# A change to a kernel

A Trainium2 kernel in raw Bass. Each change is traced through the code before it is run; then its result is given, and at the end why.

## The inputs

The reference program's inputs, by name, type and shape:

~~~text
x: float32 [8, 128, 512]
itok_B_3_7: int32 [8]
itok_Bx16_0_63: int32 [8, 16]
itok_B_207_1644: int32 [8]
L0_cond_A: float32 [8, 512, 16]
L0_cond_B: float32 [8, 16, 512]
L0_attn_weight_qkv: float32 [6144, 512]
L0_attn_weight_proj: float32 [512, 4096]
L0_cond2_Wq: float32 [4096, 512]
L0_cond2_Wk: float32 [1024, 512]
L0_cond2_Wv: float32 [1024, 512]
L0_cond2_Wo: float32 [512, 4096]
L0_cond2_q_norm_w: float32 [128]
L0_cond2_k_norm_w: float32 [128]
L0_cond2_k_cache: float32 [64, 32, 8, 128]
L0_cond2_v_cache: float32 [64, 32, 8, 128]
L0_ffn_W_base: float32 [512, 512]
L0_ffn_b_base: float32 [512]
L0_ffn_W_gate: float32 [8, 512]
L0_ffn_A: float32 [8, 16, 512]
L0_ffn_B: float32 [8, 512, 16]
~~~

## The kernel

This version passes the check below. Parts that the changes do not touch are left out, as marked.

~~~python
from contextlib import ExitStack
import numpy as np
import concourse.bass as bass
from concourse import mybir
F32 = mybir.dt.float32
F32R = mybir.dt.float32r
BF16 = mybir.dt.bfloat16
I32 = mybir.dt.int32
U32 = mybir.dt.uint32
ALU = mybir.AluOpType
ACT = mybir.ActivationFunctionType
AX = mybir.AxisListType
P = 128
N = 8
HID = 512
NC_ = HID // P
R = 16
G = 8
# ... lines 19 to 21 left out
CACHED = 512
KC = CACHED // P
KEYS = CACHED + P
E = 8
SCALE = float(1.0 / np.sqrt(128.0))
EPS_RMS = 1e-6
NEG = -3.0e38
MASKED = -1.0e30
QW = HG * P
PW = QW + 2 * P
# ... lines 32 to 36 left out
def block_program(nc, x, ids_adapter, table_pages, cache_len, lora_a, lora_b, w_qkv, w_proj, wq, wk, wv, wo,
# ... lines 38 to 41 left out
    with ctx:
        def at(name, shape, dt, kb):
            return nc.alloc_sbuf_tensor_at(name, shape, dt, offset=base0 + int(kb * KB))
# ... lines 45 to 51 stand in the diff
        prod = at("prod", [P, 2, HG, P], F32, 28)
        xin = at("xin", [P, N, HID], F32, 32)
        folded = at("folded", [P, 5, P], F32, 48)
# ... lines 55 to 61 stand in the diff
        z = at("z", [P, Z_TILES, P], F32, 108)
        st = at("st", [P, HG, 2, HID], F32R, 118)
        score = at("score", [P, N, HG, N], F32, 134)
        soft = at("soft", [P, N, HG, N], F32, 135)
# ... lines 66 to 77 stand in the diff
        sin_t = at("sin_t", [P, N, 64], F32, 104)
        cos_t = at("cos_t", [P, N, 64], F32, 106)
        maskall = at("maskall", [P, N, CACHED], BF16, 184)
        freqs = at("freqs", [P, 64], F32, 180)
        qn_b = at("qn_b", [P, P], F32, 180.25)
        kn_b = at("kn_b", [P, P], F32, 180.75)
        pages = at("pages", [P, N * 16], I32, 181.25)
        rmax = at("rmax", [P, N * HG], F32, 181.75)
        rden = at("rden", [P, N * HG], F32, 181.875)
        tabs = at("tabs", [P, N, 4, P], F32, 184)
        keyidx = at("keyidx", [P, CACHED], F32, 202.5)
        minus_w = at("minus_w", [P, 2, 64], F32, 204.5)
# ... lines 90 to 133 left out
        before = at("before", [P, E, E], F32, 182)
        ident = at("ident", [P, P], F32, 205)
        zl = at("zl", [P, N, R], F32, 205.5)
        SM = 206.0
        blockmask = at("blockmask", [P, N], F32, SM)
        pos = at("pos", [P, N], F32, SM + 0.03125)
# ... lines 140 to 146 stand in the diff
        qs = at("qs", [P, 2, HG], F32, SM + 0.375)
        mn = at("mn", [P, HG], F32, SM + 0.40625)
        den = at("den", [P, HG], F32, SM + 0.4375)
        rd = at("rd", [P, HG], F32, SM + 0.46875)
        halfs = at("halfs", [P, HG + 1], F32, SM + 0.5)
        idx_a = at("idx_a", [P, N * KC], I32, SM + 0.53125)
        idx_b = at("idx_b", [P, N * KC], I32, SM + 0.65625)
        slot8 = at("slot8", [P, 1], I32, SM + 0.78125)
        kvown = at("kvown", [P, 2, P], F32, SM + 0.8125)
        ps_a = ctx.enter_context(nc.psum_tensor("ps_a", [P, 2 * HID], F32))
        ps_b = ctx.enter_context(nc.psum_tensor("ps_b", [P, 2 * HID], F32))
        ps_t = [ctx.enter_context(nc.psum_tensor(f"ps_t{i}", [P, HID], F32)) for i in range(2)]
        ps_q = ctx.enter_context(nc.psum_tensor("ps_q", [P, HID], F32))
        ps_o = ctx.enter_context(nc.psum_tensor("ps_o", [P, HID], F32))
        ps_s = [ps_a, ps_b]
        HALF = KEYS // 2
        ps_k = ps_b[:, HID + HALF:HID + HALF + P]
        x2_d = nc.dram_tensor("x2_scratch", [N, P, HID], F32, kind="Internal").ap()
# ... lines 165 to 177 stand in the diff
        bmask_ok = sem("bmask_ok")
# ... lines 179 to 187 stand in the diff
        zT_done = sem("zT_done")
        zl_full = sem("zl_full")
        zl_done = sem("zl_done")
        tb = sem("tb")
        sin_ok = sem("sin_ok")
        tab_out = sem("tab_out")
        idx_ok = sem("idx_ok")
        wq_in = [sem(f"wq_in{i}") for i in range(2)]
        tab_ok = sem("tab_ok")
        minus_ok = sem("minus_ok")
        mask_ok = sem("mask_ok")
        wp_in = [sem(f"wp_in{i}") for i in range(2)]
        w_turned = sem("w_turned")
        w_full = sem("w_full")
        w_done = sem("w_done")
# ... lines 203 to 205 left out
        fold_full = sem("fold_full")
# ... lines 207 to 258 left out
        smx0 = sem("smx0")
# ... lines 260 to 297 left out
        PRO = HG + 2
# ... lines 299 to 305 left out
        PER_G = sum(len(groups_of(n, False)) for n in range(N))
# ... lines 307 to 313 left out
        def base_bank(n):
            return (ps_q[:, :], ps_a[:, 0:HID], ps_a[:, HID:2 * HID])[n % 3]
        def hw_bank(n):
# ... lines 317 to 323 stand in the diff
                  [(G, m) for m in T_LAST])
        def t_pos(i, name):
            return T_RING.index((i, name))
        def t_freed(i, name):
# ... lines 328 to 333 stand in the diff
                return zt_lo, 5 * (i - 1) + j + 1
# ... lines 335 to 337 left out
        def s_bank(pos):
            return ps_o if pos % 2 == 0 else ps_q
# ... lines 340 to 371 left out
            eng.sem_inc(waits_alone, 1)
# ... lines 373 to 398 stand in the diff
            def load_tables(n, par):
                sp.dma_start(tab[:, par, :, :].rearrange("p a d -> p (a d)"), tab_d[n]).then_inc(tab_in[par], 16)
                sp.dma_start(mask[:, par, 0:CACHED], mask_d[n]).then_inc(tab_in[par], 16)
            def load_wtile(g, t, slot):
                if t < HG:
                    src = wq[bass.ds(g * QW + t * P, P), :]
# ... lines 405 to 411 left out
            def scatter(g, h):
                sp.wait_ge(fo_lo, HG * g + h + 1)
                for tp in range(4):
                    sp.dma_start(fv[g % 2][2 * R * h:2 * R * h + 2 * R, tp, :, :].rearrange("p a m -> p (a m)"
                                                                                          ).bitcast(F32),
# ... lines 417 to 445 stand in the diff
            for s in range(N):
                sp.wait_ge(out2_done, N * (G - 1) + s + 1)
                sp.dma_start(x2_d[s], xin[:, s, :]).then_inc(x2_out[s % 2], 16)
            def step(g, n, last):
                J = g * N + n
                base = g * PER_G + PRO
                if g == 0 and n == 0:
                    wait_alone(sp, t_full, base)
                    load_wtile(g + 1, 0, 0)
                    load_wtile(g + 1, 1, 1)
                for name in groups_of(n, last):
                    if name[0] == "W" and int(name[1:]) + 2 < TILES_W:
                        t = int(name[1:])
                        wait_alone(sp, t_full, base + t_index(n, name, last)[0] + 1)
                        load_wtile(g + 1, t + 2, t % 2)
                    elif name[0] == "W" and g + 2 < G:
                        t = int(name[1:])
                        wait_alone(sp, t_full, base + t_index(n, name, last)[0] + 1)
# ... lines 464 to 496 left out
        def _(pool):
            pool.memset(ident[:], 0.0).then_inc(ident_ok, 1)
# ... lines 499 to 511 stand in the diff
            pool.iota(keyidx[:], pattern=[[1, CACHED]], base=0, channel_multiplier=0,
                      allow_small_or_imprecise_dtypes=True).then_inc(iota_ok, 1)
            pool.iota(slot8[:], pattern=[[0, 1]], base=0, channel_multiplier=8).then_inc(iota_ok, 1)
            pool.wait_ge(bmask_ok, 1)
            pool.affine_select(out=blockmask[:], in_=blockmask[:], compare_op=ALU.is_ge, fill=0.0, base=0,
                               pattern=[[-R, N]], channel_multiplier=1).then_inc(bmask_ok, 1)
            pool.wait_ge(bmask_ok, 2)
            pool.affine_select(out=blockmask[:], in_=blockmask[:], compare_op=ALU.is_ge, fill=0.0, base=R - 1,
# ... lines 520 to 526 stand in the diff
                rows = slice(PAGE * q, PAGE * q + PAGE)
                pool.tensor_scalar(idx_a[rows, :], pages[rows, :].rearrange("p (m q) -> p m q", q=4)[:, :, q],
                                   float(PAGE * G), float(-PAGE * G * q), ALU.mult, ALU.add).then_inc(idx_ok, 1)
            pool.wait_ge(idx_ok, 4)
            pool.tensor_tensor(idx_a[:], idx_a[:], slot8[:].broadcast_to([P, N * KC]), ALU.add).then_inc(idx_ok, 1)
            pool.wait_ge(idx_ok, 5)
            def gather(rows_d, raw, arrived, idx, n, par, chunks=range(KC)):
                for c in chunks:
                    k = n * KC + c
# ... lines 536 to 556 stand in the diff
                    if g == 0:
                        pool.wait_ge(zl_done, 1)
                    else:
                        pool.wait_ge(zt_full, 5 * g)
                for tp in range(s // 2 + 1):
                    pr = pairs_p[:, s, tp, :, :].unsqueeze(3).broadcast_to([P, HG, 2, R])
                    zz = zl[:, 2 * tp:2 * tp + 2, :].unsqueeze(1).broadcast_to([P, HG, 2, R])
                    out = z[:, Z_FIRST[s] + tp, :].rearrange("p (h t r) -> p h t r", h=HG, r=R)
                    ins = pool.tensor_tensor(out, pr, zz, ALU.mult)
                ins.then_inc(z_done, 1)
# ... lines 567 to 572 stand in the diff
                    gather(k_rows, kraw, kg_in, idx_a, g - 3, g - 3)
                if g in (5, 6):
                    gather(v_rows, vraw, vg_in, idx_a, g - 5, g - 5)
            def stats_k(J, par):
                wait_alone(pool, sq_done, J + 1)
                pool.tensor_scalar(ms[:, par, HG:], ss[:, par, HG:], 1.0 / P, EPS_RMS, ALU.mult, ALU.add
# ... lines 579 to 581 left out
            def stats_q(J, par):
# ... lines 583 to 588 left out
                pool.tensor_scalar(qs[:, par, :], rs[:, par, 0:HG], -SCALE, None, ALU.mult).then_inc(st_done, 1)
            stats_k(0, 0)
            stats_q(0, 0)
            def step(g, n, last):
# ... lines 593 to 595 left out
                if n == 0 and not last:
                    pool.tensor_scalar(idx_b[:], idx_a[:], 1.0, None, ALU.add).then_inc(ix_ok, 1)
# ... lines 598 to 641 left out
            pool.affine_select(out=before[:], in_=before[:], compare_op=ALU.is_gt, fill=0.0, base=0,
                               pattern=[[1, E], [-1, E]], channel_multiplier=0).then_inc(bias_ok, 1)
            pool.wait_ge(bias_in, 16)
            for n in range(N):
                pool.wait_ge(x2r_in[n % 2], 16 * (n // 2 + 1))
                pool.tensor_tensor(x2r[:, n % 2, :], x2r[:, n % 2, :], bias_b[:], ALU.add).then_inc(x2b, 1)
# ... lines 648 to 650 left out
            return pe.matmul(o, l_hi, r_hi, start=False, stop=stop)
# ... lines 652 to 664 stand in the diff
                    freed, count = t_freed(*T_RING[pos - 2])
                    pe.wait_ge(freed, count)
                for c, src in enumerate(srcs):
                    mm = pe.transpose(ps_t[pos % 2][:, c * P:(c + 1) * P], src, ident[:])
                return mm
            def w_group(t):
# ... lines 671 to 676 stand in the diff
                ring(g, f"P{h}", [wpraw[g % 2][:, ot, h * P:(h + 1) * P] for ot in range(NC_)]).then_inc(p_full, 1)
            def z_group(i, j):
                g = i - 1
                pe.wait_ge(z_done, N * g + Z_OF[4 * j + 3] + 1)
                ring(i, f"Z{j}", [z[:, 4 * j + c, :] for c in range(4)]).then_inc(zt_full, 1)
            def c_group(t):
                if t == 0:
                    pe.wait_ge(w0_in, 64)
                ring(G, f"C{t}", [wraw[:, t, c * P:(c + 1) * P] for c in range(NC_)]).then_inc(w0_full, 1)
# ... lines 686 to 699 stand in the diff
            def mix_product(g):
# ... lines 701 to 704 left out
                for h in range(HG):
                    mm = pe.matmul(o[:, h * P:(h + 1) * P], folded[:, h, :], folded[:, 4, :], start=True, stop=True)
                mm.then_inc(mix_full, 1)
# ... lines 708 to 725 left out
            def z_out(i, s):
# ... lines 727 to 733 left out
                for k in range(k0, k1 + 1):
                    tp = k - k0
                    mm = mm3(pe, o_bank(s), zT_hi[:, k, :], zT_lo[:, k, :], fv[g % 2][:, tp, 0, :],
                             fv[g % 2][:, tp, 1, :], k == k0, k == k1)
                mm.then_inc(out2_full, 1)
            def x2_transposes(s):
                pe.wait_ge(out2_done, N * (G - 1) + s + 1)
                if s >= 2:
                    pe.wait_ge(x2t_lo, s - 1)
# ... lines 743 to 760 stand in the diff
            for n in range(N):
# ... lines 762 to 768 stand in the diff
            fold(0, 4)
            fold(0, 5)
            p_group(0, 0)
# ... lines 772 to 789 stand in the diff
                for t in range(4):
# ... lines 791 to 823 left out
            def transposed(idx, bank, outs_ins):
                pe.wait_ge(t_lo, idx + 1)
                for o, i in outs_ins:
                    mm = pe.transpose(ps_t[bank][:, o * P:(o + 1) * P], i, ident[:])
                return mm.then_inc(t_full, 1)
# ... lines 829 to 834 left out
            def project_q(n, wpar, cs):
                for c in cs:
                    wh, wl = (w[:, bass.ds(wpar, 1), c, 0:QW].rearrange("p a m -> p (a m)") for w in (wa_hi, wa_lo))
                    mm = mm3(pe, ps_q[:, :], x2T_hi[:, c, n, :], x2T_lo[:, c, n, :], wh, wl, c == 0, c == NC_ - 1)
                if cs[-1] == NC_ - 1:
                    mm.then_inc(aq_full, 1)
            def w0_tail(t):
                transposed(t, t % 2, [(c, wpraw[0][:, t, c * P:(c + 1) * P]) for c in range(NC_)])
            def project_kv(n, wpar):
                for c in range(NC_):
                    wh, wl = (w[:, bass.ds(wpar, 1), c, QW:PW].rearrange("p a m -> p (a m)") for w in (wa_hi, wa_lo))
# ... lines 846 to 1028 left out
            def gate(n):
# ... lines 1030 to 1032 left out
                for c in range(NC_):
                    mm = mm3(pe, ps_b[:, (n % 2) * HID:(n % 2) * HID + P + E], x2T_hi[:, c, n, :],
                             x2T_lo[:, c, n, :], gaT_hi[:, c, :], gaT_lo[:, c, :], c == 0, c == NC_ - 1)
                mm.then_inc(g_full, 1)
            def base_product(n):
# ... lines 1038 to 1040 left out
                for c in range(NC_):
                    mm = mm3(pe, base_bank(n), x2T_hi[:, c, n, :],
# ... lines 1043 to 1085 left out
            hw_transpose(N - 1)
# ... lines 1087 to 1097 stand in the diff
                          ).then_inc(pages_in, 16)
            for n in range(N):
                act.wait_ge(xt_full, n + 1)
                act.activation(xT[:, :, n, :], ps_t[n % 2][:, :].rearrange("p (c b) -> p c b", c=NC_), ACT.Copy
                               ).then_inc(xt_act, 1)
            def ring(i, name):
                return ps_t[t_pos(i, name) % 2]
# ... lines 1105 to 1110 stand in the diff
                act.activation(wpT_hi[:, h, :], ring(g, f"P{h}")[:, :], ACT.Copy).then_inc(p_hi, 1)
            def z_copy(i, j):
                act.wait_ge(zt_full, 5 * (i - 1) + j + 1)
                if i == 1 and j == 0:
                    act.wait_ge(sin_ok, 2)
                act.activation(zT_hi[:, 4 * j:4 * j + 4, :].rearrange("p k m -> p (k m)"), ring(i, f"Z{j}")[:, :],
                               ACT.Copy).then_inc(zt_hi, 1)
            def c_copy(t):
                act.wait_ge(w0_full, t + 1)
                act.activation(w_dst(wa_hi, wo_hi, 0, t),
                               ring(G, f"C{t}")[:, :].rearrange("p (c m) -> p c m", c=NC_), ACT.Copy).then_inc(w0_hi, 1)
            def fold_copy(g):
                act.wait_ge(fold_full, g + 1)
                act.activation(folded[:, :, :].rearrange("p a m -> p (a m)"), ps_a[:, 0:5 * P], ACT.Copy
                               ).then_inc(fold_done, 1)
                act.activation(fvs_hi[:, :], ps_a[:, 5 * P:6 * P], ACT.Copy).then_inc(fvs_hi_ok, 1)
            def mix_copy(g):
                act.wait_ge(mix_full, g + 1)
                act.activation(mix[:, :, :].rearrange("p h m -> p (h m)"), s_bank(9 * g)[:, :], ACT.Copy
# ... lines 1130 to 1137 stand in the diff
            def soft_exp(g):
# ... lines 1139 to 1141 left out
            def x2_hi(s):
# ... lines 1143 to 1163 stand in the diff
                z_copy(i, 1)
# ... lines 1165 to 1188 left out
            def copy_hi(idx, bank, dst, width=HID):
# ... lines 1190 to 1193 left out
                act.activation(dst, src, ACT.Copy).then_inc(t_hi, 1)
# ... lines 1195 to 1202 left out
            def own_k_hi(J, par):
                act.wait_ge(kt_full, J + 1)
                act.activation(kT_hi[:, par, CACHED:KEYS], ps_k, ACT.Copy).then_inc(kt_hi, 1)
# ... lines 1206 to 1313 left out
            def hw_copy(n):
# ... lines 1315 to 1317 left out
                act.activation(hwT[:, n % 2, :], hw_bank(n), ACT.Copy).then_inc(ht_done, 1)
# ... lines 1319 to 1333 left out
            hw_copy(N - 2)
# ... lines 1335 to 1401 stand in the diff
            def products_s(g, s):
                w = R * (s + 1)
# ... lines 1404 to 1408 left out
                dve.tensor_tensor(prod[:, s % 2, :, 0:w], src, zz, ALU.mult).then_inc(y_done, 1)
            def sums_s(g, s):
# ... lines 1411 to 1413 left out
                dve.tensor_reduce(score[:, s, :, 0:s + 1],
                                  prod[:, s % 2, :, 0:R * (s + 1)].rearrange("p h (t r) -> p h t r", r=R),
                                  AX.X, ALU.add).then_inc(y_red, 1)
# ... lines 1417 to 1427 left out
            def soft_sum(g):
                dve.wait_ge(exp2, g + 1)
                dve.tensor_reduce(rden[:, :], soft_rows(), AX.X, ALU.add).then_inc(smx, 1)
# ... lines 1431 to 1435 left out
                rr = rden[:, :].rearrange("p (s h) -> p s h", h=HG).unsqueeze(3).broadcast_to([P, N, HG, 2])
                for tp in range(N // 2):
                    dve.tensor_tensor(pairs_p[:, :, tp, :, :], soft[:, :, :, 2 * tp:2 * tp + 2], rr, ALU.mult
                                      ).then_inc(prob, 1)
            def p_low(g, h):
                dve.wait_ge(p_hi, HG * g + h + 1)
# ... lines 1442 to 1447 stand in the diff
                                  hi.bitcast(F32), ALU.subtract).then_inc(zt_lo, 1)
            def c_low(t):
                dve.wait_ge(w0_hi, t + 1)
                dve.tensor_tensor(w_dst(wa_lo, wo_lo, 0, t),
                                  ring(G, f"C{t}")[:, :].rearrange("p (c m) -> p c m", c=NC_),
# ... lines 1453 to 1463 left out
            def x2_sum(i, s):
# ... lines 1465 to 1468 left out
                dve.tensor_tensor(xin[:, s, :], o_bank(s), xin[:, s, :], ALU.add).then_inc(out2_done, 1)
# ... lines 1470 to 1499 left out
            soft_sum(0)
# ... lines 1501 to 1509 stand in the diff
                p_low(i, 0)
# ... lines 1511 to 1821 left out
    for i, (shape, dtype) in enumerate(_OUTS):
# ... lines 1823 to 1828 left out
~~~

## The check

Each version is built for the chip and then run in the instruction-level simulator with its race detector on. The run must end, and the outputs must be finite and agree with the reference within bounds. A version can fail by a data race, a semaphore race, a deadlock, NaN or inf, wrong values, a read of memory that it has not written, or a refusal by the build. The simulator fills memory that was never written with NaN and refuses most reads of bytes that still belong to an earlier tile. The race detector takes semaphore waits and drains, with what follows from them, as order. Queue order serves between TensorE's matmuls and transposes, except in the row-tile case below; on another engine it does not order a compute instruction's write after an earlier compute instruction's read, whatever the distance. It also counts as data races, when nothing orders them, two engines on one PSUM bank and 32-partition quadrant, reads included; two matmuls from different row tiles of one tiling mode into one bank and quadrant; and two Pool instructions in which different Q7 cores both read or both write the same 16 partitions, the cores being counted from each operand's start partition. A wait on an engine's compute instruction covers its earlier compute instructions. Most reads of SBUF or PSUM bytes last written under another tensor's name are refused, padding included.

## Change 1, to the kernel above

~~~diff
--- before.py
+++ after.py
@@ -45,7 +45,8 @@
         def sem(name):
             return ctx.enter_context(nc.semaphore(name))
         wraw = at("wraw", [P, 6, HID], F32, 148)
-        wblk = [at("wblk", [P, NC_, 24, 32], F32, 148), at("wblk_second", [P, NC_, 24, 32], F32, 108)]
+        wblk = at("wblk", [P, NC_, 24, 32], F32, 148)
+        wraw1 = at("wraw1", [P, 6, HID], F32, 184)
         wpraw = [at("wpraw0", [P, HG, HID], F32, 172), at("wpraw1", [P, HG, HID], F32, 12)]
         wpT_hi = at("wpT_hi", [P, HG, HID], F32R, 20)
         wpT_lo = at("wpT_lo", [P, HG, HID], F32R, 160)
@@ -55,7 +56,7 @@
         fvs_hi = at("fvs_hi", [P, P], F32R, 51)
         fvs_lo = at("fvs_lo", [P, P], F32R, 51.5)
         mix = at("mix", [P, HG, P], F32, 52)
-        aall = at("aall", [P, N, NC_, R], F32, 54)
+        aall = at("aall", [P, NC_, P], F32, 54)
         fv = [at("fv0", [P, 4, 2, HID], F32R, 56), at("fv1", [P, 4, 2, HID], F32R, 72)]
         zT_hi = at("zT_hi", [P, Z_TILES, P], F32R, 88)
         zT_lo = at("zT_lo", [P, Z_TILES, P], F32R, 98)
@@ -66,12 +67,16 @@
         pairs_p = at("pairs_p", [P, N, N // 2, HG, 2], F32, 182)
         wT = [at("wT0", [P, NC_, 6 * P], F32, 136), at("wT1", [P, NC_, 6 * P], F32, 0)]
         zlT = at("zlT", [P, N, P], F32, 168)
-        adapt = at("adapt", [P, 1], I32, 183)
-        row16 = at("row16", [P, 1], I32, 183.03125)
-        rows_b = at("rows_b", [P, 1], I32, 183.0625)
+        ids_i = at("ids_i", [P, N], I32, 183)
+        ids_f = at("ids_f", [P, N], F32, 183.03125)
         xT = at("xT", [P, NC_, N, P], F32, 72)
-        bsel = at("bsel", [P, HID], F32, 88)
+        ball = at("ball", [P, HID], F32, 88)
         bselT = at("bselT", [P, NC_, P], F32, 90)
+        araw = at("araw", [P, N, NC_ * R], F32, 92)
+        araw_j = at("araw_j", [P, NC_, N, R], F32, 196)
+        aT = at("aT", [P, P, NC_], F32, 94)
+        choose = at("choose", [P, N, R], F32, 96)
+        row_less_rank = at("row_less_rank", [P, R], F32, 96.5)
         theta = at("theta", [P, N, 64], F32, 98)
         turns = at("turns", [P, N, 64], F32, 100)
         turns2 = at("turns2", [P, N, 64], F32, 102)
@@ -140,7 +145,6 @@
         len_i = at("len_i", [P, N], I32, SM + 0.0625)
         len_f = at("len_f", [P, N], F32, SM + 0.09375)
         tok = at("tok", [P, 1], F32, SM + 0.125)
-        id_sb = at("id_sb", [1, N], I32, SM + 0.15625)
         ss = at("ss", [P, 2, HG + 1], F32, SM + 0.1875)
         ms = at("ms", [P, 2, HG + 1], F32, SM + 0.25)
         rs = at("rs", [P, 2, HG + 1], F32, SM + 0.3125)
@@ -165,13 +169,14 @@
         tab_d = nc.dram_tensor("tab_scratch", [N, P, 4 * P], F32, kind="Internal").ap()
         mask_d = nc.dram_tensor("mask_scratch", [N, P, CACHED], BF16, kind="Internal").ap()
         freq_d = nc.inline_tensor(inverse_frequencies().reshape(1, 64), "rotary_freqs").ap()
-        row_d = nc.inline_tensor((np.arange(P, dtype=np.int32) % R).reshape(P, 1), "row_in_adapter").ap()
         b_rows = lora_b.rearrange("a r i -> (a r) i")
         k_rows = k_cache.rearrange("a s g d -> (a s g) d")
         v_rows = v_cache.rearrange("a s g d -> (a s g) d")
         x_in = [sem(f"x_in{i}") for i in range(N // 2)]
-        id_in = sem("id_in")
-        lora_in = sem("lora_in")
+        ids_in = sem("ids_in")
+        ball_in = sem("ball_in")
+        araw_in = sem("araw_in")
+        len_in = sem("len_in")
         small_in = sem("small_in")
         pages_in = sem("pages_in")
         ident_ok = sem("ident_ok")
@@ -179,9 +184,13 @@
         iota_ok = sem("iota_ok")
         xt_full = sem("xt_full")
         xt_act = sem("xt_act")
-        adapt_in = sem("adapt_in")
-        row_ok = sem("row_ok")
-        bsel_in = sem("bsel_in")
+        rank_ok = sem("rank_ok")
+        choose_ok = sem("choose_ok")
+        aj_ok = sem("aj_ok")
+        at_full = sem("at_full")
+        at_done = sem("at_done")
+        as_full = sem("as_full")
+        a_done = sem("a_done")
         bt_full = sem("bt_full")
         bt_done = sem("bt_done")
         zT_full = sem("zT_full")
@@ -317,7 +326,7 @@
             return ps_b[:, (n % 2) * HID + 2 * P:(n % 2) * HID + 3 * P]
         LATE_DMAS = 3 + E
         TB_ANGLES = 16
-        T_FIRST = ["W0", "W1", "W2", "W3", "W4", "W5", "P0", "P1", "P2", "P3"]
+        T_FIRST = ["W0", "W1", "W2", "W3", "W4", "W5", "P0", "P1", "V0", "V1", "P2", "V2", "P3", "V3", "V4", "V5"]
         T_BOTH = ["Z0", "Z1", "P0", "P1", "Z2", "P2", "P3", "Z3", "Z4"]
         T_LAST = ["C0", "C1", "C2", "C3", "C4", "Z0", "C5", "Z1", "Z2", "Z3", "Z4"]
         T_RING = ([(0, m) for m in T_FIRST] + [(i, m) for i in range(1, G) for m in T_BOTH] +
@@ -328,6 +337,8 @@
             kind, j = name[0], int(name[1])
             if kind == "W":
                 return w_done, j + 1
+            if kind == "V":
+                return w_done, 6 + j + 1
             if kind == "P":
                 return p_lo, HG * i + j + 1
             if kind == "Z":
@@ -373,26 +384,19 @@
         block = ctx.enter_context(nc.Block())
         @block.sync
         def _(sp):
-            sp.dma_start(id_sb[:], ids_adapter.rearrange("(o n) -> o n", o=1)).then_inc(id_in, 16)
             for n in range(0, N, 2):
                 sp.dma_start(xin[:, n:n + 2, :], x[n:n + 2].rearrange("n b i -> b n i")).then_inc(x_in[n // 2], 16)
             def load_w(g):
                 blocks = w_qkv[g * 6 * P:(g + 1) * 6 * P, :].rearrange("(k b) (c i a) -> i b c k a", b=32, c=NC_, i=4)
                 for i in range(4):
-                    sp.dma_start(wblk[1 if g == 1 else 0][32 * i:32 * i + 32, :, :, :],
-                                 blocks[i]).then_inc(wq_in[g % 2], 16)
+                    sp.dma_start(wblk[32 * i:32 * i + 32, :, :, :], blocks[i]).then_inc(wq_in[g % 2], 16)
             def load_wp(g):
                 sp.dma_start(wpraw[g % 2][:], w_proj[:, g * QW:(g + 1) * QW].rearrange("(t p) e -> p t e", p=P)
                              ).then_inc(wp_in[g % 2], 16)
+            sp.dma_start(araw[:], lora_a.rearrange("a (p j) r -> p a (j r)", j=NC_)).then_inc(araw_in, 16)
             sp.dma_start(wraw[:], w_qkv[0:6 * P, :].rearrange("(t p) o -> p t o", p=P)).then_inc(wq_in[0], 16)
-            sp.wait_ge(id_in, 16)
-            for n in range(N):
-                a_id = sp.value_load(id_sb[0:1, n:n + 1], min_val=0, max_val=7)
-                sp.dma_start(aall[:, n, :, :],
-                             lora_a[bass.ds(a_id, 1), :, :].rearrange("a (j p) r -> (a p) j r", j=NC_)
-                             ).then_inc(lora_in, 16)
             load_wp(0)
-            load_w(1)
+            sp.dma_start(wraw1[:], w_qkv[6 * P:12 * P, :].rearrange("(t p) o -> p t o", p=P)).then_inc(wq_in[1], 16)
             load_wp(1)
             sp.wait_ge(w_done, 6)
             load_w(2)
@@ -417,29 +421,29 @@
                                  st[2 * R * tp:2 * R * tp + 2 * R, h, :, :].rearrange("p a m -> p (a m)").bitcast(F32)
                                  ).then_inc(fv_in[g % 2], 16)
             for g in range(G):
-                if g == 0:
+                if g >= 1 and g + 2 < G:
+                    sp.wait_ge(w_turned, 4 * g)
+                    load_w(g + 2)
+                if g == 1:
                     sp.wait_ge(tab_ok, 8)
                     for n in range(N):
                         sp.dma_start(tab_d[n], tabs[:, n, :, :].rearrange("p a d -> p (a d)")).then_inc(tab_out, 16)
-                if g >= 1 and g + 2 < G:
-                    sp.wait_ge(w_turned, 4 * (g + 1))
-                    load_w(g + 2)
                 for h in range(HG):
                     scatter(g, h)
                 if g + 2 < G:
                     load_wp(g + 2)
-                if g == 0:
+                if g == 2:
                     for n in range(N):
                         sp.wait_ge(mask_ok, n + 1)
                         sp.dma_start(mask_d[n], maskall[:, n, :]).then_inc(tab_out, 16)
                 if g == G - 2:
-                    sp.wait_ge(w_turned, 4 * (G - 1))
+                    sp.wait_ge(w_turned, 4 * (G - 2))
                     sp.dma_start(wraw[:, 0:HG, :], wq[0:QW, :].rearrange("(t p) i -> p t i", p=P)
                                  ).then_inc(w0_in, 16)
                     sp.dma_start(wraw[:, HG, :], wk[0:P, :]).then_inc(w0_in, 16)
                     sp.dma_start(wraw[:, HG + 1, :], wv[0:P, :]).then_inc(w0_in, 16)
                     sp.dma_start(wpraw[0][:], wo[:, 0:QW].rearrange("(t p) e -> p t e", p=P)).then_inc(w0_in, 16)
-                if g == 1:
+                if g == 4:
                     sp.wait_ge(tab_out, 32 * N)
                     load_tables(0, 0)
                     load_tables(1, 1)
@@ -499,13 +503,8 @@
             pool.wait_ge(ident_ok, 1)
             pool.affine_select(out=ident[:], in_=ident[:], compare_op=ALU.not_equal, fill=1.0, base=0,
                                pattern=[[-1, P]], channel_multiplier=1).then_inc(ident_ok, 1)
-            pool.wait_ge(adapt_in, 32)
-            pool.tensor_scalar(rows_b[:], adapt[:], float(R), None, ALU.mult).then_inc(row_ok, 1)
-            pool.wait_ge(row_ok, 1)
-            pool.tensor_tensor(rows_b[:], rows_b[:], row16[:], ALU.add).then_inc(row_ok, 1)
-            pool.wait_ge(row_ok, 2)
-            pool.indirect_dma_start(bsel[:, :], None, b_rows,
-                                    bass.IndirectOffsetOnAxis(rows_b[:, 0:1].bitcast(U32), 0)).then_inc(bsel_in, 16)
+            pool.iota(row_less_rank[:], pattern=[[-1, R]], base=0, channel_multiplier=1,
+                      allow_small_or_imprecise_dtypes=True).then_inc(rank_ok, 1)
             pool.memset(blockmask[:], 1.0).then_inc(bmask_ok, 1)
             pool.iota(tok[:], pattern=[[0, 1]], base=0, channel_multiplier=1,
                       allow_small_or_imprecise_dtypes=True).then_inc(iota_ok, 1)
@@ -520,7 +519,9 @@
                                pattern=[[R, N]], channel_multiplier=-1).then_inc(bmask_ok, 1)
             pool.memset(halfs[:], -0.5).then_inc(iota_ok, 1)
             pool.memset(mask[:, :, CACHED:KEYS], 0.0).then_inc(iota_ok, 1)
-            pool.wait_ge(bsel_in, 16)
+            pool.wait_ge(araw_in, 16)
+            pool.tensor_copy(araw_j[:, :, :, :], araw[:, :, :].rearrange("p a (j r) -> p j a r", j=NC_)
+                             ).then_inc(aj_ok, 1)
             pool.wait_ge(pages_in, 16)
             pool.wait_ge(iota_ok, 5)
             for q in range(4):
@@ -536,21 +537,29 @@
                     pool.indirect_dma_start(raw[:, par, c, :], None, rows_d,
                                             bass.IndirectOffsetOnAxis(idx[:, k:k + 1].bitcast(U32), 0)
                                             ).then_inc(arrived[par], 16)
-            pool.wait_ge(sin_ok, 2)
-            pool.wait_ge(small_in, 64)
-            for which, w in ((0, qn_b), (2, kn_b)):
-                pool.tensor_scalar(minus_w[:, which // 2, :], w[:, 64:128], -1.0, None, ALU.mult).then_inc(minus_ok, 1)
-            pool.wait_ge(minus_ok, 2)
-            for which, w in ((0, qn_b), (2, kn_b)):
-                for half in range(2):
-                    wh = w[:, 64 * half:64 * half + 64].unsqueeze(1).broadcast_to([P, N, 64])
-                    pool.tensor_tensor(tabs[:, :, which, 64 * half:64 * half + 64], cos_t[:], wh, ALU.mult
+            def tables():
+                pool.wait_ge(w_done, 12)
+                pool.wait_ge(sin_ok, 2)
+                pool.wait_ge(small_in, 32)
+                for which, w in ((0, qn_b), (2, kn_b)):
+                    pool.tensor_scalar(minus_w[:, which // 2, :], w[:, 64:128], -1.0, None, ALU.mult).then_inc(minus_ok, 1)
+                pool.wait_ge(minus_ok, 2)
+                for which, w in ((0, qn_b), (2, kn_b)):
+                    for half in range(2):
+                        wh = w[:, 64 * half:64 * half + 64].unsqueeze(1).broadcast_to([P, N, 64])
+                        pool.tensor_tensor(tabs[:, :, which, 64 * half:64 * half + 64], cos_t[:], wh, ALU.mult
+                                           ).then_inc(tab_ok, 1)
+                    pool.tensor_tensor(tabs[:, :, which + 1, 0:64], sin_t[:],
+                                       minus_w[:, which // 2, :].unsqueeze(1).broadcast_to([P, N, 64]), ALU.mult
                                        ).then_inc(tab_ok, 1)
-                pool.tensor_tensor(tabs[:, :, which + 1, 0:64], sin_t[:],
-                                   minus_w[:, which // 2, :].unsqueeze(1).broadcast_to([P, N, 64]), ALU.mult
-                                   ).then_inc(tab_ok, 1)
-                pool.tensor_tensor(tabs[:, :, which + 1, 64:128], sin_t[:],
-                                   w[:, 0:64].unsqueeze(1).broadcast_to([P, N, 64]), ALU.mult).then_inc(tab_ok, 1)
+                    pool.tensor_tensor(tabs[:, :, which + 1, 64:128], sin_t[:],
+                                       w[:, 0:64].unsqueeze(1).broadcast_to([P, N, 64]), ALU.mult).then_inc(tab_ok, 1)
+            def masks():
+                pool.wait_ge(tab_out, 16 * N)
+                pool.wait_ge(tb, 1)
+                for n in range(N):
+                    pool.tensor_scalar(maskall[:, n, :], keyidx[:], len_f[:, n:n + 1], MASKED, ALU.is_ge, ALU.mult
+                                       ).then_inc(mask_ok, 1)
             def z_products(g, s):
                 if s == 0:
                     pool.wait_ge(prob, 4 * (g + 1))
@@ -567,6 +576,10 @@
             for g in range(G):
                 for s in range(N):
                     z_products(g, s)
+                if g == 0:
+                    tables()
+                if g == 1:
+                    masks()
                 if g == 3:
                     pool.wait_ge(tab_out, 32 * N)
                 if g in (3, 4):
@@ -652,13 +665,20 @@
         @block.tensor
         def _(pe):
             pe.wait_ge(ident_ok, 2)
-            for n in range(N):
+            def x_transposes(n):
                 pe.wait_ge(x_in[n // 2], 16)
                 if n >= 2:
                     pe.wait_ge(xt_act, n - 1)
                 for c in range(NC_):
                     mm = pe.transpose(ps_t[n % 2][:, c * P:(c + 1) * P], xin[:, n, c * P:(c + 1) * P], ident[:])
                 mm.then_inc(xt_full, 1)
+            def lora_b_product(h):
+                pe.wait_ge(xt_act, 4 * h + 4)
+                for c in range(NC_):
+                    mm = pe.matmul(ps_b[:, h * HID:(h + 1) * HID], bselT[:, c, :],
+                                   xT[:, c, 4 * h:4 * h + 4, :].rearrange("p n b -> p (n b)"),
+                                   start=(c == 0), stop=(c == NC_ - 1))
+                mm.then_inc(zT_full, 1)
             def ring(i, name, srcs):
                 pos = t_pos(i, name)
                 if pos >= 2:
@@ -671,6 +691,10 @@
                 if t == 0:
                     pe.wait_ge(wq_in[0], 16)
                 ring(0, f"W{t}", [wraw[:, t, c * P:(c + 1) * P] for c in range(NC_)]).then_inc(w_full, 1)
+            def v_group(t):
+                if t == 0:
+                    pe.wait_ge(wq_in[1], 16)
+                ring(0, f"V{t}", [wraw1[:, t, c * P:(c + 1) * P] for c in range(NC_)]).then_inc(w_full, 1)
             def p_group(g, h):
                 if h == 0:
                     pe.wait_ge(wp_in[g % 2], 16 * (g // 2 + 1))
@@ -686,14 +710,16 @@
             def fold(g, t):
                 if g == 0:
                     pe.wait_ge(w_done, t + 1)
+                elif g == 1:
+                    pe.wait_ge(w_done, 6 + t + 1)
                 elif t == 0:
-                    pe.wait_ge(w_turned, 4 * g)
+                    pe.wait_ge(w_turned, 4 * (g - 1))
                 if g >= 1 and t == 0:
                     pe.wait_ge(fo_lo, HG * (g - 1) + 3)
                 if g >= 1 and t == 4:
                     pe.wait_ge(fo_lo, HG * g)
                 for j in range(NC_):
-                    mm = pe.matmul(ps_a[:, t * P:(t + 1) * P], wT[g % 2][:, j, t * P:(t + 1) * P], aall[:, :, j, :],
+                    mm = pe.matmul(ps_a[:, t * P:(t + 1) * P], wT[g % 2][:, j, t * P:(t + 1) * P], aall[:, j, :],
                                    start=(j == 0), stop=(j == NC_ - 1))
                 if t == 5:
                     mm.then_inc(fold_full, 1)
@@ -743,18 +769,30 @@
                 for c in range(NC_):
                     mm = pe.transpose(f_bank(s)[:, c * P:(c + 1) * P], xin[:, s, c * P:(c + 1) * P], ident[:])
                 mm.then_inc(x2t_full, 1)
-            pe.wait_ge(bsel_in, 16)
+            chosen = choose[:, :, :].rearrange("p n r -> p (n r)")
+            for n in range(4):
+                x_transposes(n)
+            pe.wait_ge(choose_ok, 2)
+            pe.wait_ge(ball_in, 16)
             for c in range(NC_):
-                mm = pe.transpose(ps_q[:, c * P:(c + 1) * P], bsel[:, c * P:(c + 1) * P], ident[:])
+                mm = pe.matmul(ps_o[:, c * P:(c + 1) * P], ball[:, c * P:(c + 1) * P], chosen, start=True, stop=True)
             mm.then_inc(bt_full, 1)
-            pe.wait_ge(xt_act, N)
+            x_transposes(4)
+            x_transposes(5)
             pe.wait_ge(bt_done, 1)
-            for h in range(2):
-                for c in range(NC_):
-                    mm = pe.matmul(ps_b[:, h * HID:(h + 1) * HID], bselT[:, c, :],
-                                   xT[:, c, 4 * h:4 * h + 4, :].rearrange("p n b -> p (n b)"),
-                                   start=(c == 0), stop=(c == NC_ - 1))
-                mm.then_inc(zT_full, 1)
+            lora_b_product(0)
+            x_transposes(6)
+            x_transposes(7)
+            pe.wait_ge(aj_ok, 1)
+            for j in range(NC_):
+                mm = pe.transpose(ps_q[:, j * P:(j + 1) * P], araw_j[:, j, :, :].rearrange("p a r -> p (a r)"), ident[:])
+            mm.then_inc(at_full, 1)
+            lora_b_product(1)
+            pe.wait_ge(at_done, 1)
+            for c in range(NC_):
+                mm = pe.matmul(ps_a[:, c * P:(c + 1) * P], aT[:, 32 * c:32 * c + 32, :].rearrange("q p j -> q (p j)"),
+                               chosen, start=True, stop=True)
+            mm.then_inc(as_full, 1)
             w_group(0)
             w_group(1)
             pe.wait_ge(zT_done, 2)
@@ -762,7 +800,7 @@
                 mm = pe.matmul(ps_o[:, n * R:(n + 1) * R], zlT[:, n, :], ident[:, n * R:(n + 1) * R],
                                start=True, stop=True)
             mm.then_inc(zl_full, 1)
-            pe.wait_ge(lora_in, 16 * N)
+            pe.wait_ge(a_done, 1)
             for t in range(4):
                 fold(0, t)
                 w_group(t + 2)
@@ -772,18 +810,24 @@
             p_group(0, 1)
             pe.wait_ge(zl_done, 1)
             mix_product(0)
+            v_group(0)
+            v_group(1)
             p_group(0, 2)
             fold_out(0, 0)
             scores_s(0, 0)
             scores_s(0, 1)
+            v_group(2)
             p_group(0, 3)
             scores_s(0, 2)
             fold_out(0, 1)
             scores_s(0, 3)
+            v_group(3)
             scores_s(0, 4)
             fold_out(0, 2)
+            v_group(4)
             scores_s(0, 5)
             fold_out(0, 3)
+            v_group(5)
             scores_s(0, 6)
             scores_s(0, 7)
             for i in range(1, G):
@@ -1087,11 +1131,10 @@
             experts(N - 1)
         @block.scalar
         def _(act):
-            act.dma_start(adapt[:], ids_adapter.rearrange("(n o) -> n o", o=1).unsqueeze(1).broadcast_to([N, R, 1])
-                          ).then_inc(adapt_in, 16)
-            act.dma_start(row16[:], row_d).then_inc(adapt_in, 16)
-            act.dma_start(len_i[:], cache_len.rearrange("(o n) -> o n", o=1).broadcast_to([P, N])).then_inc(small_in, 16)
-            act.dma_start(freqs[:], freq_d.broadcast_to([P, 64])).then_inc(small_in, 16)
+            act.dma_start(ids_i[:], ids_adapter.rearrange("(o n) -> o n", o=1).broadcast_to([P, N])).then_inc(ids_in, 16)
+            act.dma_start(ball[:], b_rows).then_inc(ball_in, 16)
+            act.dma_start(len_i[:], cache_len.rearrange("(o n) -> o n", o=1).broadcast_to([P, N])).then_inc(len_in, 16)
+            act.dma_start(freqs[:], freq_d.broadcast_to([P, 64])).then_inc(len_in, 16)
             act.dma_start(qn_b[:], q_norm.rearrange("(o d) -> o d", o=1).broadcast_to([P, P])).then_inc(small_in, 16)
             act.dma_start(kn_b[:], k_norm.rearrange("(o d) -> o d", o=1).broadcast_to([P, P])).then_inc(small_in, 16)
             act.dma_start(pages[:], table_pages.rearrange("(o n) k -> o (n k)", o=1).broadcast_to([P, N * 16])
@@ -1105,6 +1148,10 @@
             def w_copy(t):
                 act.wait_ge(w_full, t + 1)
                 act.activation(wT[0][:, :, t * P:(t + 1) * P], ring(0, f"W{t}")[:, :].rearrange("p (c b) -> p c b", c=NC_),
+                               ACT.Copy).then_inc(w_done, 1)
+            def v_copy(t):
+                act.wait_ge(w_full, 6 + t + 1)
+                act.activation(wT[1][:, :, t * P:(t + 1) * P], ring(0, f"V{t}")[:, :].rearrange("p (c b) -> p c b", c=NC_),
                                ACT.Copy).then_inc(w_done, 1)
             def p_copy(g, h):
                 act.wait_ge(p_full, HG * g + h + 1)
@@ -1130,8 +1177,6 @@
                                ).then_inc(mix_done, 1)
             def out_copy(g, h):
                 act.wait_ge(fo_full, HG * g + h + 1)
-                if g == 0 and h == 0:
-                    act.wait_ge(w_turned, 4)
                 if g >= 1 and h == 0:
                     act.wait_ge(fv_in[(g - 1) % 2], 16 * 16 * ((g - 1) // 2 + 1))
                 act.activation(st[:, h, 0, :], f_bank(h), ACT.Copy).then_inc(fo_hi, 1)
@@ -1143,21 +1188,27 @@
                 act.wait_ge(x2t_full, s + 1)
                 act.activation(x2T_hi[:, :, s, :], f_bank(s).rearrange("p (c b) -> p c b", c=NC_), ACT.Copy
                                ).then_inc(x2t_hi, 1)
+            for t in range(6):
+                w_copy(t)
             act.wait_ge(tb, TB_ANGLES)
             act.activation(sin_t[:], sin_t[:], ACT.Sin).then_inc(sin_ok, 1)
             act.activation(cos_t[:], cos_t[:], ACT.Sin).then_inc(sin_ok, 1)
-            for t in range(6):
-                w_copy(t)
             fold_copy(0)
             p_copy(0, 0)
             p_copy(0, 1)
             mix_copy(0)
+            v_copy(0)
+            v_copy(1)
             p_copy(0, 2)
             out_copy(0, 0)
+            v_copy(2)
             p_copy(0, 3)
             out_copy(0, 1)
+            v_copy(3)
             out_copy(0, 2)
+            v_copy(4)
             out_copy(0, 3)
+            v_copy(5)
             soft_exp(0)
             for i in range(1, G):
                 z_copy(i, 0)
@@ -1335,67 +1386,74 @@
             hw_copy(N - 1)
         @block.vector
         def _(dve):
+            c1 = 6.28125
+            c2 = float(2 * np.pi - c1)
+            magic = 1.5 * 2.0 ** 23
             def angles():
-                dve.wait_ge(small_in, 64)
+                dve.wait_ge(len_in, 32)
                 dve.wait_ge(iota_ok, 5)
-                c1 = 6.28125
-                c2 = float(2 * np.pi - c1)
-                magic = 1.5 * 2.0 ** 23
                 dve.tensor_copy(len_f[:], len_i[:]).then_inc(tb, 1)
                 dve.wait_ge(tb, 1)
                 dve.tensor_scalar(pos[:], len_f[:], tok[:, 0:1], None, ALU.add).then_inc(tb, 1)
                 dve.wait_ge(tb, 2)
                 dve.tensor_tensor(theta[:], pos[:].unsqueeze(2).broadcast_to([P, N, 64]),
                                   freqs[:].unsqueeze(1).broadcast_to([P, N, 64]), ALU.mult).then_inc(tb, 1)
-                dve.wait_ge(tb, 3)
-                i = 3
-                for dst, quarter in ((sin_t, 0.0), (cos_t, 0.25)):
-                    dve.tensor_scalar(turns[:], theta[:], float(1 / (2 * np.pi)), quarter, ALU.mult, ALU.add
-                                      ).then_inc(tb, 1)
-                    dve.wait_ge(tb, i + 1)
-                    dve.tensor_scalar(turns2[:], turns[:], magic, None, ALU.add).then_inc(tb, 1)
-                    dve.wait_ge(tb, i + 2)
-                    dve.tensor_scalar(turns[:], turns2[:], -magic, None, ALU.add).then_inc(tb, 1)
-                    dve.wait_ge(tb, i + 3)
-                    dve.scalar_tensor_tensor(out=turns2[:], in0=turns[:], scalar=-c1, in1=theta[:],
-                                             op0=ALU.mult, op1=ALU.add).then_inc(tb, 1)
-                    dve.wait_ge(tb, i + 4)
-                    dve.scalar_tensor_tensor(out=dst[:], in0=turns[:], scalar=-c2, in1=turns2[:],
-                                             op0=ALU.mult, op1=ALU.add).then_inc(tb, 1)
-                    dve.wait_ge(tb, i + 5)
-                    i += 5
+            def reduced(dst, quarter, i):
+                dve.wait_ge(tb, i)
+                dve.tensor_scalar(turns[:], theta[:], float(1 / (2 * np.pi)), quarter, ALU.mult, ALU.add
+                                  ).then_inc(tb, 1)
+                dve.wait_ge(tb, i + 1)
+                dve.tensor_scalar(turns2[:], turns[:], magic, None, ALU.add).then_inc(tb, 1)
+                dve.wait_ge(tb, i + 2)
+                dve.tensor_scalar(turns[:], turns2[:], -magic, None, ALU.add).then_inc(tb, 1)
+                dve.wait_ge(tb, i + 3)
+                dve.scalar_tensor_tensor(out=turns2[:], in0=turns[:], scalar=-c1, in1=theta[:],
+                                         op0=ALU.mult, op1=ALU.add).then_inc(tb, 1)
+                dve.wait_ge(tb, i + 4)
+                dve.scalar_tensor_tensor(out=dst[:], in0=turns[:], scalar=-c2, in1=turns2[:],
+                                         op0=ALU.mult, op1=ALU.add).then_inc(tb, 1)
+            def bounded():
+                dve.wait_ge(tb, 13)
                 dve.tensor_scalar(cos_t[:], cos_t[:], float(np.pi / 2), None, ALU.add).then_inc(tb, 1)
-                dve.wait_ge(tb, i + 1)
+                dve.wait_ge(tb, 14)
                 for dst in (sin_t, cos_t):
                     dve.tensor_scalar(dst[:], dst[:], 3.1415925, -3.1415925, ALU.min, ALU.max).then_inc(tb, 1)
-                assert i + 3 == TB_ANGLES
-            def masks():
-                dve.wait_ge(tab_out, 16 * N)
-                for n in range(N):
-                    dve.tensor_scalar(maskall[:, n, :], keyidx[:], len_f[:, n:n + 1], MASKED, ALU.is_ge, ALU.mult
-                                      ).then_inc(mask_ok, 1)
-            def turn(g, cs=range(NC_)):
-                for c in cs:
-                    if c == 0:
-                        dve.wait_ge(wq_in[g % 2], 64 * (g // 2) + (64 if g % 2 else 16))
-                        if g >= 2:
-                            dve.wait_ge(fold_full, g - 1)
-                    dve.transpose(wT[g % 2][:, c, :], wblk[1 if g == 1 else 0][:, c, :, :].rearrange("p k a -> p (k a)")).then_inc(w_turned, 1)
-            angles()
-            dve.wait_ge(bt_full, 1)
-            dve.tensor_copy(bselT[:, :, :].rearrange("p c m -> p (c m)"), ps_q[:, :]).then_inc(bt_done, 1)
-            dve.memset(score[:], NEG).then_inc(smx0, 1)
-            dve.wait_ge(bmask_ok, 3)
-            for h in range(2):
+                assert TB_ANGLES == 16
+            def turn(g):
+                dve.wait_ge(wq_in[g % 2], 64 * (g // 2) + 16)
+                dve.wait_ge(fold_full, g - 1)
+                for c in range(NC_):
+                    dve.transpose(wT[g % 2][:, c, :], wblk[:, c, :, :].rearrange("p k a -> p (k a)")
+                                  ).then_inc(w_turned, 1)
+            def lora_b_rows(h):
                 dve.wait_ge(zT_full, h + 1)
                 dve.tensor_tensor(zlT[:, 4 * h:4 * h + 4, :],
                                   ps_b[:, h * HID:(h + 1) * HID].rearrange("p (n b) -> p n b", n=4),
                                   blockmask[:, 4 * h:4 * h + 4].unsqueeze(2).broadcast_to([P, 4, P]), ALU.mult
                                   ).then_inc(zT_done, 1)
+            dve.wait_ge(ids_in, 16)
+            dve.tensor_copy(ids_f[:], ids_i[:]).then_inc(choose_ok, 1)
+            dve.wait_ge(choose_ok, 1)
+            dve.wait_ge(rank_ok, 1)
+            dve.scalar_tensor_tensor(out=choose[:, :, :], in0=ids_f[:].unsqueeze(2).broadcast_to([P, N, R]),
+                                     scalar=float(R), in1=row_less_rank[:].unsqueeze(1).broadcast_to([P, N, R]),
+                                     op0=ALU.mult, op1=ALU.is_equal).then_inc(choose_ok, 1)
+            dve.memset(score[:], NEG).then_inc(smx0, 1)
+            dve.wait_ge(bt_full, 1)
+            dve.tensor_copy(bselT[:, :, :].rearrange("p c m -> p (c m)"), ps_o[:, :]).then_inc(bt_done, 1)
+            angles()
+            reduced(sin_t, 0.0, 3)
+            dve.wait_ge(at_full, 1)
+            dve.tensor_copy(aT[:, :, :], ps_q[:, :].rearrange("q (j p) -> q p j", j=NC_)).then_inc(at_done, 1)
+            dve.wait_ge(bmask_ok, 3)
+            lora_b_rows(0)
+            dve.wait_ge(as_full, 1)
+            dve.tensor_copy(aall[:, :, :].rearrange("p c m -> p (c m)"), ps_a[:, 0:HID]).then_inc(a_done, 1)
+            lora_b_rows(1)
+            reduced(cos_t, 0.25, 8)
+            bounded()
             dve.wait_ge(zl_full, 1)
             dve.tensor_copy(zl[:, :, :].rearrange("p n r -> p (n r)"), ps_o[:, 0:P]).then_inc(zl_done, 1)
-            dve.wait_ge(zl_done, 1)
-            turn(1)
             dve.wait_ge(smx0, 1)
             def ring(i, name):
                 return ps_t[t_pos(i, name) % 2]
@@ -1442,6 +1500,8 @@
                 dve.tensor_tensor(wpT_lo[:, h, :], ring(g, f"P{h}")[:, :], wpT_hi[:, h, :].bitcast(F32), ALU.subtract
                                   ).then_inc(p_lo, 1)
             def z_low(i, j):
+                if i == 1 and j == 3:
+                    dve.wait_ge(tab_ok, 8)
                 dve.wait_ge(zt_hi, 5 * (i - 1) + j + 1)
                 hi = zT_hi[:, 4 * j:4 * j + 4, :].rearrange("p k m -> p (k m)")
                 dve.tensor_tensor(zT_lo[:, 4 * j:4 * j + 4, :].rearrange("p k m -> p (k m)"), ring(i, f"Z{j}")[:, :],
@@ -1501,9 +1561,6 @@
             for i in range(1, G):
                 if i + 1 < G:
                     turn(i + 1)
-                if i == 1:
-                    masks()
-                    dve.wait_ge(tab_ok, 8)
                 z_low(i, 0)
                 z_low(i, 1)
                 fold_low(i)
~~~

### Trace

1. Hunks in order.
- SBUF: one `wblk` (148); new `wraw1` (184), `ids_i`, `ids_f`, `ball` (88), `araw` (92), `araw_j` (196), `aT` (94), `choose` (96), `row_less_rank` (96.5); `aall` reshaped to [P,4,128]; `id_sb` gone.
- Semaphores: new `ids_in`, `ball_in`, `araw_in`, `len_in`, `rank_ok`, `choose_ok`, `aj_ok`, `at_full`, `at_done`, `as_full`, `a_done`.
- `T_FIRST` gains V0..V5, freed by `w_done, 6+j+1`.
- SP: `load_w` always fills `wblk`; group 1 goes into `wraw1`; `w_turned` counts drop by 4; stores of `tabs` move to g=1, masks to g=2, `load_tables` to g=4.
- Pool: iota, `araw_j` copy, `tables()` after g=0, `masks()` after g=1.
- PE: adapter selection by matmul into `ps_o`, `ps_a`, with transposes of `araw_j` into `ps_q`; `v_group`; `fold` waits.
- ACT: new loads, `v_copy`, Sin moved after `w_copy`, `w_turned >= 4` wait removed.
- DVE: `angles` split, `choose` built, `turn(1)` and `masks` removed, `tab_ok` wait moved into `z_low(1,3)`.

2. Placement in KiB per partition. `wraw1` is 184–196, `araw_j` 196–198, `araw` 92–94, `aT` 94–96, `choose` 96–96.5, `row_less_rank` 64 B from 96.5, `theta` from 98: no overlap among them. `wraw1` aliases `tabs` (184–200) and `maskall` (184–192); `araw_j` aliases `tabs`. The 88–98 group aliases `zT_hi`. `wT1` is 0–12. Lines 90 to 133 are left out, so other tenants of 0–12 and 196–198 are unseen.

3. Selection values. `row_less_rank[p,r] = p - r`; `choose[p,n,r] = (16*id[n] == p - r)`, one-hot at p = 16·id+r. With `min_val=0, max_val=7`, `b_rows` has 128 rows, matching `ball`. The matmul gives `ps_o[i, c, (n r)] = ball[16id+r, c*128+i]`, the old transposed `bsel`. For A: `araw[p,a,(j r)] = A[a,4p+j,r]`; the transpose gives `ps_q[(a r), j, p]`; the copy gives `aT[q,p,j]`, flat column 4p+j = hidden index. Slice `32c:32c+32` covers hidden 128c..128c+127, so `aall[m,c,(n r)] = A[id, 128c+m, r]`, as the old `(j p)` layout. Single matmuls carry `start=True, stop=True`, 128 fp32 columns each.

4. Layout of `wT1`. `wraw1` is loaded exactly as `wraw`, rows 768..1535; `v_group`/`v_copy` mirror `w_group`/`w_copy`, and `fold` reads both parities with one expression. Consistent.

5. Ring order. PE issues W0..W5, P0, P1, V0, V1, P2, V2, P3, V3, V4, V5, equal to `T_FIRST`; ACT copies in that order. `w_done` is ACT only: 1–6 for W, 7–12 for V. V0 (position 8) waits `p_lo >= 1`, P2 (10) waits `w_done >= 7`, V5 (15) waits 10, Z0 and Z1 of i=1 wait 11 and 12. 16 entries keep the parity that 10 had. `fold(1,t)` waits 7..12. Does W0 overwrite `ps_t[0]` under ACT's copy? `lora_b_product(1)` waits `xt_act >= 8` earlier.

6. Turn counts. `turn(2)` now gives `w_turned` 1–4, `turn(g)` 4(g−1); `fold(g)` waits 4(g−1). `load_w(3)` at g=1 waits 4, `load_w(7)` at g=5 waits 20 = `turn(6)`; g=6 waits 24 = `turn(7)` before `wraw` reloads. `wq_in[0]`: 16, 80, 144, 208; `wq_in[1]`: 16, 80 (`turn(3)`), 144, 208; `64*(g//2)+16` matches. Can `load_w(3)` feed `v_group`'s wait for 16? It follows `turn(2)`, which waits `fold_full >= 1`... that is only `fold(0)`. On DVE, though, `turn(2)` follows `soft_sum(0)`, which waits `exp2 >= 1`; `soft_exp(0)` follows `v_copy(5)` on ACT, so the V groups are done. SP also passed `scatter(0,3)`, behind `v_copy(4)`.

7. Removed `w_turned >= 4` in `out_copy(0,0)`: it guarded `wblk_second` (108–120) against `st` (118). That tensor no longer exists.

8. PSUM. `ps_o`: `bt` matmuls, DVE copy (`bt_done`), PE waits `bt_done` before the `zl` matmuls. `ps_q`: transposes, DVE copy, PE waits `at_done` before anything later. `ps_a` bank 0: DVE copy gives `a_done`, waited before `fold(0,0)`. `ps_b`: DVE reads bank 0 in `lora_b_rows(0)` while PE writes bank 1; each half is 2 KiB, a bank of its own.

9. `tb` counts: `angles` 1–3, `reduced(sin)` 4–8, `reduced(cos)` waits 8 and gives 9–13, `bounded` 14, then 15–16 = `TB_ANGLES`. The wait for 8 orders the `turns`/`turns2` rewrite after sin's reads. `len_in` needs both DMAs (32), `small_in` now has two (32); both waits are full counts.

10. Startup cycles? DVE `choose` needs `ids_in`, `rank_ok` only. `angles` needs `iota_ok >= 5`, issued on Pool before the `araw_in` wait. `as_full` needs `at_done`, given before `lora_b_rows(0)`; PE waits `zT_done >= 2` after `as_full`. ACT's `tb >= 16` wait sits after `w_copy(5)`; `bounded` depends on nothing later than `zT_full >= 2`. No loop forms.

11. `tabs` over `wraw1` and `araw_j`. `tables()` waits `w_done >= 12`, which follows `w_full >= 12`, covering PE's reads of both. Pool's own write of `araw_j` is ordered through `aj_ok`. SP stores at g=1 after `tab_ok >= 8`; `masks()` waits `tab_out >= 128`, and only the eight table stores can contribute, since mask stores need `mask_ok`. At g=2 the total reaches 256, waited at Pool g=3 and SP g=4. `len_f` is covered by `tb >= 1`, `keyidx` by `iota_ok >= 5`.

12. `sin_t`/`cos_t` (104–108) alias `zT_lo` (98–108), tiles 12–19 at 0.5 KiB each, so j=3 and j=4; `z_low(1,3)` waits `tab_ok >= 8`. Tiles 0–11 cover `theta`, `turns`, `turns2`, read by DVE: `z_low(1,0)` waits `zt_hi`, behind `sin_ok >= 2` and `tb >= 16`. That chain also orders `zT_hi` over `araw`, `aT`, `choose`, `row_less_rank`, `ball`: `tb >= 16` covers earlier DVE reads, `zt_full` the PE reads, `aj_ok` via PE the Pool read.

13. Pool cycle? `z_products(1,0)` waits `zt_full >= 5`, and Z4 of i=1 waits `zt_lo` of Z2 only; `tables()` precedes it and needs nothing from i=1. `masks()` needs SP at g=1: `w_turned >= 4`, `tab_ok >= 8`, both reachable. `scatter(2,·)` precedes the `mask_ok` wait without depending on it.

14. Longer life of `freqs` (180–180.25), `qn_b`, `kn_b` (to 181.25), `len_f`, `minus_w`, `keyidx`: they are now read after g=0 and g=1. `rmax` starts at 181.75 and `wpraw0` ends at 180. `ids_i`/`ids_f` at 183: `pairs_p` is 8·4·4·2·4 = 1024 B, 182–183, so it ends just below.

15. Operands. The new Pool copy and `masks` start at partition 0 for every operand and touch SBUF only; `masks` runs an `is_ge`/`mult` pointer-scalar op with bf16 output on Pool, on which the Trainium skill does not say. DVE's two SBUF inputs for `choose` both start in quadrant 0. Stationary operands flatten contiguously; `chosen` is contiguous fp32.

16. Weighing. Counts, layouts and aliases close on printed lines. The riskiest new access is `tables()` writing over `wraw1` and `araw_j`, closed by `pool.wait_ge(w_done, 12)`; next is `zT_lo` over `sin_t`, closed by the `tab_ok` wait in `z_low(1,3)`. Residual risk lies in unseen tenants of 0–12 and 184–200 and in the Pool operand forms. The forecast is a pass.

Verdict before the run: it passes the check (chance of passing: 69 in 100).

### Result

The version failed with a data race.

~~~text
RaceCondition: Serialization hazard (Pool instruction with Q7 core 2 reading SBUF partitions 32-47 then Pool instruction with Q7 core 0 reading SBUF partitions 32-47): the earlier instruction is Pool instruction #17 and engine Pool is only synchronized with Pool instructions through #16 when the current instruction issues; two Q7 cores both reading, or both writing, the same 16 SBUF partitions at the same time can corrupt data and hang the Pool engine (seen on trn2 hardware). Make the Pool engine wait for the earlier instruction's completion before it issues the current one.
Earlier instruction:
I-941 :  PL TensorCopy wait:S[araw_in]>=16 out=[dt.float32@araw_j_81_set:[[512, 128], [1, 512]]] in=[dt.float32@araw_80_set:[[512, 128], [16, 4], [64, 8], [1, 16]]]  update:S[aj_ok]++1
Current instruction:
I-945 :  PL TensorScalarPtr out=[dt.int32@idx_a_160_set+1024:[[32, 32], [1, 32]]] in=[dt.int32@pages_94_set+4097:[[128, 32], [4, 32]], 256, -256] op0=AluOpType.mult reverse0=False op1=AluOpType.add reverse1=False apply_transpose=False is_tensor_scalar_addr=False is_scalar_tensor_tensor=False is_tensor_tensor_scan=False negate_second_output=False  update:S[idx_ok]++1
~~~

## Trying a fix

The message sets Pool instruction #17, the new full-height `araw_j` copy (I-941), against I-945, one of the `idx_a` scalings. Cores count from the operand's start partition: the copy starts at 0, so core 2 reads partitions 32-47. The q = 1 scaling starts at `PAGE * q` = 32, where core 0 reads the same partitions. Pool is synchronized only through #16, because `pool.wait_ge(iota_ok, 5)` covers the memsets before the copy and nothing waits on the copy itself. The change put the copy between them, where `bsel_in` had been awaited. The slices at q = 2 and 3, and the writes to `idx_a`, have the same exposure. The repair makes Pool wait for `aj_ok` before the loop; one wait serves every slice. The later printed `tables()` and `masks()` start at partition 0.

~~~diff
--- before.py
+++ after.py
@@ -525,4 +525,5 @@
             pool.wait_ge(pages_in, 16)
             pool.wait_ge(iota_ok, 5)
+            pool.wait_ge(aj_ok, 1)
             for q in range(4):
                 rows = slice(PAGE * q, PAGE * q + PAGE)
~~~

The copy raises `aj_ok` to 1 on completion, so every sliced scaling then issues after both its reads and its writes. The copy needs only `araw_in`, already awaited, so the wait closes no cycle, and the wait of PE for the same count is unaffected. No space or count changes. The remaining risk is a fault that this early stop hid, chiefly in the moved tables and masks or in left-out tenants; a pass is likelier. Chance of passing: 77 in 100.

The patched version passed the check.

The pass confirms that this ordering was the only fault the check found. The patch cures it: Pool really waits for the copy to complete. It gives up only the overlap of the copy with the scalings. "nothing waits on the copy itself" is true of Pool alone, since PE has `pe.wait_ge(aj_ok, 1)`. No other printed place needs the same mend. The patched version was not run on a chip.

## Why change 1 failed

The rule comes from the check: two Pool instructions in which different Q7 cores both read, or both write, the same 16 partitions must be ordered by a wait or a drain. Only the partitions count, not the tensors. In the passing kernel the `mask` memset was the last Pool compute instruction before the loop, so `iota_ok >= 5` covered all of them. The Trainium skill page "GPSIMD Engine Reference" confirms that consecutive Pool instructions are no barrier between cores.

The trace in hindsight. Step 15 stopped short: "The new Pool copy and `masks` start at partition 0 for every operand and touch SBUF only". That is true of both taken by themselves, but the rule concerns pairs, and the step did not check where the copy's Pool neighbours start. No step visited the loop a few lines below, where `rows = slice(PAGE * q, PAGE * q + PAGE)` moves the start partition for q ≥ 1.

Step 11 called the copy "ordered through `aj_ok`", which holds for `tables()` by way of PE and `w_done`, but the failing version has no printed `aj_ok` wait on Pool before the loop. Step 10 had even noted that the five `iota_ok` increments are issued before the `araw_in` wait, and so before the copy, but did not apply this to the loop.

Step 13 is wrong that Z4 of i=1 waits `zt_lo` of Z2: two places before Z4 in `T_BOTH` stands P3, so it waits `p_lo`. Step 14 is wrong about `freqs`, whose only printed read is in `angles()`, before the group loops. Step 10 is wrong that `bounded` depends on nothing later than `zT_full >= 2`: DVE also waits `as_full` before it, which PE raises after `zT_full` reaches 2; its finding that no loop forms still holds. None of these slips bears on this fault. The trace named no second fault, and the patched version showed none.

To carry over. When a Pool instruction is inserted near Pool instructions whose operands start at another partition, look for 16 partitions that different cores would both read or both write. Between such a pair Pool needs a wait that covers the earlier instruction, or a drain, even if the tensors are unrelated and only read. An existing wait covers only instructions up to the one that gives its count.
